# A change to a kernel

A Trainium2 kernel in raw Bass for eight cores. Each change is traced through the code before it is run; then its result is given, and at the end why.

## The inputs

From the reference program:

~~~python
kernel_name = 'mk_perceiver_d1_seqx_r2_5f099f'
~~~

The reference program's inputs, by name, type and shape, before any split over the cores:

~~~text
x: float32 [32, 64, 512]
ctx_512: float32 [32, 512, 256]
L0_xattn_Wq: float32 [512, 512]
L0_xattn_bq: float32 [512]
L0_xattn_Wk: float32 [256, 512]
L0_xattn_bk: float32 [512]
L0_xattn_Wv: float32 [256, 512]
L0_xattn_bv: float32 [512]
L0_attn_Wq: float32 [512, 512]
L0_attn_bq: float32 [512]
L0_attn_gq: float32 [512]
L0_attn_betaq: float32 [512]
L0_attn_Wk: float32 [512, 512]
L0_attn_bk: float32 [512]
L0_attn_gk: float32 [512]
L0_attn_betak: float32 [512]
L0_attn_Wv: float32 [512, 512]
L0_attn_bv: float32 [512]
L0_attn_gv: float32 [512]
L0_attn_betav: float32 [512]
L0_attn_Wfq: float32 [512, 512]
L0_attn_bfq: float32 [512]
L0_attn_Wfk: float32 [512, 512]
L0_attn_bfk: float32 [512]
L0_attn_ga: float32 [512]
L0_attn_ba: float32 [512]
L0_attn_W1: float32 [512, 2048]
L0_attn_b1: float32 [2048]
L0_attn_W2: float32 [2048, 512]
L0_attn_b2: float32 [512]
L0_ffn_gate_w: float32 [512, 8]
L0_ffn_experts: float32 [8, 512, 512]
~~~

## The kernel

This version passes the check below. Parts that the changes do not touch are left out, as marked.

~~~python
import concourse.bass as bass
from concourse import mybir
from contextlib import ExitStack
CORES = 8
B, NQ, D = 32, 64, 512
BC = B // CORES
NK, KD = 512, 256
H, DH = 16, 32
MLP = 2048
E, SLOTS = 8, 8
P = 128
TOK = BC * NQ
T = TOK // P
BPT = P // NQ
DC, CC, KC = D // P, KD // P, NK // P
# ... lines 16 to 21 left out
R = T * E
# ... lines 23 to 37 left out
DENSE = E - GATHERED
U_GATHERED = U_EXP + 2 * DENSE
UNITS = U_EXP + 2 * E
# ... lines 41 to 60 left out
COL_WIDTH = len(COLS) * DC + MLP // P + DC * E
# ... lines 62 to 83 left out
    return SPLIT[:SPLIT.index(u) + 1]
def stage_slot(n):
    return n % STAGES
def in_stage(u):
    return stage_slot(SPLIT.index(u))
def second_half(j):
    return stage_slot(len(SPLIT) + j)
def build(nc, d, out):
    fp32 = mybir.dt.float32
    f32r = mybir.dt.float32r
    bf16 = mybir.dt.bfloat16
    u32 = mybir.dt.uint32
    ALU = mybir.AluOpType
    ACT = mybir.ActivationFunctionType
    AX = mybir.AxisListType.X
    PARTS = ((0, 0), (0, 1), (1, 0))
    ctx = ExitStack()
    with ctx:
        def sb(name, shape, dt=fp32):
            return ctx.enter_context(nc.sbuf_tensor(name, shape, dt))
        def sem(name):
            return ctx.enter_context(nc.semaphore(name))
        cst = sb("cst", [P, CONST_WIDTH])
        c = {n: cst[:, a:b] for n, (a, b) in CONST_COLS.items()}
        rows = sb("rows", [P, len(ROWS), D])
        row = {n: rows[:, i, :] for i, n in enumerate(ROWS)}
        cols = sb("cols", [P, COL_WIDTH])
        col = {n: cols[:, i * DC:(i + 1) * DC] for i, n in enumerate(COLS)}
        b1c = cols[:, len(COLS) * DC:len(COLS) * DC + MLP // P]
        gw = cols[:, len(COLS) * DC + MLP // P:COL_WIDTH].rearrange("p (c e) -> p c e", c=DC)
        res = sb("res", [P, T, D])
        xn = sb("xn", [P, T, D])
        bias_raw = xn[:, :, :].rearrange("p t f -> p (t f)")
        bias = sb("bias", [P, 2 * D], f32r)
        quad_of = sb("quad_of", [P, QUADS, P], f32r)
        idle = sb("idle", [P, 512], bf16)
        probs = sb("probs", [P, T, NK])
        pT = sb("pT", [P, T, KC, P])
        stage = sb("stage", [P, STAGES, UNIT])
        ring = sb("ring", [P, RING, 2, UNIT], f32r)
        xT = sb("xT", [P, 2, DC, TOK], f32r)
        G_SLOTS = 4
        gT = sb("gT", [P, G_SLOTS, 2, 2, TOK], f32r)
        oT = sb("oT", [P, 2, CC, TOK], f32r)
        qT = sb("qT", [P, 2, DC, TOK], f32r)
# ... lines 129 to 135 stand in the diff
        ctxT = area[:, HALF:2 * HALF].rearrange("p (c b k) -> p c b k", c=CC, b=BC)
        W = T * D
        at = [0]
        def place(width):
            at[0] += width
            return area[:, at[0] - width:at[0]]
        qn = place(W).rearrange("p (t f) -> p t f", t=T)
        pqT = qn.rearrange("p t f -> p (t f)").rearrange("p (c q) -> p c q", c=DC)
        kv = place(BC * DC * KVW)
        kn = kv[:, 0:W].rearrange("p (t f) -> p t f", t=T)
        kv = kv.rearrange("p (b c w) -> p b c w", b=BC, c=DC)
        sv = place(T * DC * KVW).rearrange("p (t c w) -> p t c w", t=T, c=DC)
        g32 = place(W).rearrange("p (s f q) -> p s f q", s=2, f=2)
        DENSE_PRODUCTS = DENSE * T
        KEPT = DENSE_PRODUCTS - 4
        kept = area[:, 0:KEPT * D].rearrange("p (n f) -> p n f", n=KEPT)
        held = area[:, KEPT * D:KEPT * D + PARTED * UNIT].rearrange("p (j k f) -> p j k f", j=PARTED, k=2)
        tail_at = KEPT * D + PARTED * UNIT
        wonT = area[:, tail_at:tail_at + 2 * T * P].rearrange("p (g t r) -> p g t r", g=2, t=T)
        routedT = area[:, tail_at + 2 * T * P:tail_at + 2 * T * P + DC * T * ROUTED].rearrange("p (k r) -> p k r", k=DC)
        assert tail_at + 2 * T * P + DC * T * ROUTED <= at[0]
        pk = place(W).rearrange("p (t f) -> p t f", t=T)
        y = pk
        on = place(W).rearrange("p (t f) -> p t f", t=T)
        wcode = on[:, 0, 0:T * P].rearrange("p (t s) -> p t s", t=T)
        wgate = on[:, 1, 0:T * P].rearrange("p (t s) -> p t s", t=T)
        lm = place(TOK)
        picks = lm[:, 0:T * P]
        s0kv = place(BC * DC * HC).rearrange("p (b c h) -> p b c h", b=BC, c=DC)
        aT = sb("aT", [P, CC * TOK])
        o32 = aT[:, :].rearrange("p (t c) -> p t c", t=T)
        aT = aT[:, :].rearrange("p (c q) -> p c q", c=CC)
        minus_half = sb("minus_half", [P, 1])
        amax = sb("amax", [P, T, 1])
        abias = sb("abias", [P, T])
        lsum = sb("lsum", [P, T])
        rl = sb("rl", [P, T])
        pm = sb("pm", [P, T, DC, DH])
        phi0 = sb("phi0", [P, DC])
        zero_key = sb("zero_key", [P, DC, HC])
        lneg = sb("lneg", [P, T, 2])
        lsm = sb("lsm", [P, T, 4])
        s0in = sb("s0in", [P, T, BPT * DC])
        den = sb("den", [P, T, DC, HC])
        gates_pad = sb("gates_pad", [P, DH])
        gates = gates_pad[:, 0:R]
# ... lines 182 to 191 left out
        raw_T = xn.rearrange("p t (c q) -> p t c q", c=DC)
# ... lines 193 to 201 left out
        NORMS = ["x", "x1", "q", "k", "v", "o", "y"]
        bn_all = sb("bn_all", [P, len(NORMS), T, 9])
        bn = {n: bn_all[:, i] for i, n in enumerate(NORMS)}
        mv = {n: sb("mv_" + n, [P, T, 2]) for n in NORMS}
        rstd = {n: sb("rstd_" + n, [P, T]) for n in NORMS}
        banks = ctx.enter_context(nc.psum_tensor("banks", [P, 8, 512], fp32))
        col_inv = banks[:, 1, 2 * R:3 * R]
        row_sum = banks[:, 1, 3 * R:3 * R + T]
        XT_BANKS = {"x": (2, 3), "x1": (2, 3), "o": (6, 4), "y": (6, 7)}
        XT_NTH = {"x": 0, "x1": 1, "o": 2, "y": 3}
        GATE_BANK = 0
        RAW_BANK = 1
# ... lines 214 to 233 left out
        def bank(k):
            return banks[:, k, :]
        def two_banks(k):
            return banks[:, k:k + 2, 0:2 * KVW].rearrange("p a (k w) -> p a k w", k=2)
        def split(ap, n):
            return ap.rearrange("p (a b) -> p a b", a=n)
        def bc(ap, n, shape):
            return ap.unsqueeze(n).broadcast_to(shape)
        def chunks(ap):
            return split(ap, 2)
# ... lines 244 to 265 left out
        rstd_ready = {n: sem("rstd_ready_" + n) for n in NORMS}
# ... lines 267 to 271 left out
        gs_mm, raw_mm, raw_ready, mean_ready = (sem(n) for n in ("gs_mm", "raw_mm", "raw_ready", "mean_ready"))
        xn_added, res_ready = [sem(f"xn_added{t}") for t in range(T)], sem("res_ready")
        xT_mm, xT_hi, xT_lo = sem("xT_mm"), sem("xT_hi"), sem("xT_lo")
# ... lines 275 to 279 left out
        x1_ready, x2_ready = sem("x1_ready"), sem("x2_ready")
# ... lines 281 to 289 left out
        gl_mm, gates_ready = sem("gl_mm"), sem("gates_ready")
# ... lines 291 to 318 left out
        def whole(i, j):
            if i == 0:
                return rows[:, 2 * j:2 * j + 2, :] if j < WHOLE else held[:, j - WHOLE]
            return split(stage[:, second_half(j), :], 2)
# ... lines 323 to 327 left out
        def low(eng, u):
            wait_high(eng, u)
            return eng.tensor_tensor(half(u, 1), stage[:, in_stage(u), :], half(u, 0).bitcast(fp32), ALU.subtract)
        block = ctx.enter_context(nc.Block())
        @block.sync
        def _(sp):
# ... lines 334 to 344 left out
            sp.dma_start(res[:, 0, :], d["x"][0]).then_inc(in_x[0], 16)
            sp.dma_start(res[:, 1, :], d["x"][1]).then_inc(in_x[1], 16)
# ... lines 347 to 353 left out
            for t in range(T):
                part = slice(t * HALF // T, (t + 1) * HALF // T)
                sp.dma_start(area[:, part], d["ctx"][:, part]).then_inc(in_ctx[t], 16)
                if t == 0:
                    sp.dma_start(cst[:, P:LATE], d["consts"][:, P:LATE]).then_inc(in_const, 16)
                    sp.wait_ge(xT_mm, T)
# ... lines 360 to 379 left out
            for n, (t, a, b) in enumerate(SCATTERS):
                part = slice(a * WIDTH, b * WIDTH)
                sp.wait_ge(x3_ready, n + 1)
                sp.dma_start(out[t][:, part], res[:, t, part]).then_inc(out_done, 16)
            sp.wait_ge(out_done, 16 * len(SCATTERS))
        @block.gpsimd
        def _(pool):
            count = [0]
            def edge(ins):
                ins.then_inc(pool_chain, 1)
                count[0] += 1
                return count[0]
            def rsqrt(n, t):
                pool.wait_ge(mv_ready[n], t + 1)
                pool.tensor_tensor(rstd[n][:, t:t + 1], mv[n][:, t, 1:2], minus_half[:, :], ALU.pow)\
                    .then_inc(rstd_ready[n], 1)
# ... lines 396 to 401 left out
            def quads():
                pool.wait_ge(in_const, 16)
                for q in range(QUADS):
                    pool.tensor_scalar(quad_of[:, q, :], c["ones"], c["block_mask"][:, P + q:P + q + 1], None, ALU.mult)\
                        .then_inc(quads_ready, 1)
            def add_norm(t):
                pool.wait_ge(norm_ready["x1"], t + 1)
                pool.tensor_tensor(res[:, t, :], res[:, t, :], xn[:, t, :], ALU.add).then_inc(xn_added[t], 1)
            v = edge(pool.memset(minus_half[:, :], -0.5))
# ... lines 411 to 416 left out
            pool.tensor_tensor(bk_pair[:, :, 1], col["x_bk"], bk_pair[:, :, 0].bitcast(fp32), ALU.subtract).then_inc(vec_pairs, 1)
# ... lines 418 to 425 left out
            def residual(t):
                pool.wait_ge(norm_ready["o"], t + 1)
                pool.wait_ge(xn_added[t], 1)
                pool.tensor_tensor(res[:, t, :], res[:, t, :], on[:, t, :], ALU.add).then_inc(res_ready, 1)
# ... lines 430 to 454 left out
        def _(act):
            done = [0]
            def highs(upto):
                upto = split_upto(min(upto, U_GATHERED - 1))[1:]
                for u in upto[done[0]:]:
# ... lines 460 to 462 left out
                    act.copy(half(u, 0), stage[:, in_stage(u), :]).then_inc(hi_split, 1)
                done[0] = max(done[0], len(upto))
            def high_halves(dst, t, bk, mm, nth, ready):
                act.wait_ge(mm, nth)
                for i in range(2):
                    act.copy(dst[:, 0, 2 * i:2 * i + 2, tile_cols(t)], split(bank(bk), DC)[:, 2 * i:2 * i + 2, :])\
                        .then_inc(ready, 1)
            def norm_high(n, t):
                high_halves(xT, t, XT_BANKS[n][t], xT_mm, XT_NTH[n] * T + t + 1, xT_hi)
# ... lines 472 to 475 left out
            act.copy(bk_pair[:, :, 0], col["x_bk"]).then_inc(vec_high, 1)
# ... lines 477 to 485 left out
            act.copy(aT, banks[:, XK_BANKS, 0:TOK]).then_inc(aT_ready, 1)
# ... lines 487 to 490 left out
            def probs_copy(t):
                act.wait_ge(pT_mm, t + 1)
                act.copy(pT[:, t], split(bank(2 + t), KC)).then_inc(pT_ready, 1)
# ... lines 494 to 497 left out
            def attended_high(t):
                act.wait_ge(oT_mm, t + 1)
                act.copy(oT[:, 0, :, tile_cols(t)], split(bank(2 + t)[:, 0:CC * P], CC)).then_inc(oT_hi, 1)
# ... lines 501 to 539 left out
                    ins = act.activation(halves[:, o, :], halves[:, o, :], ACT.Tanh, bias=col["bfq"][:, f:f + 1])
                ins.then_inc(tanh_q, 1)
                act.wait_ge(tanh_q, u + 1)
                act.activation(pqT[:, 2 * u:2 * u + 2, :], halves, ACT.Identity, bias=1.0).then_inc(pq_ready, 1)
            def second_blocks(t):
                act.wait_ge(kv_mm, t + 1)
                for h in range(HC):
                    act.activation(kv[:, t * BPT + 1, :, h * DH:(h + 1) * DH].rearrange("p (a k) w -> p a k w", a=2),
                                   two_banks(KV_PAIRS[t][1])[:, :, :, h * DH:(h + 1) * DH], ACT.Copy,
                                   scale=c["block_mask"][:, P + h:P + h + 1]).then_inc(kv_block, 1)
            def attended_T(t):
                act.wait_ge(xn_added[t], 1)
                act.wait_ge(xT_mm, XT_NTH["o"] * T + t + 1)
                for i in range(2):
                    act.copy(raw_T[:, t, 2 * i:2 * i + 2], split(bank(XT_BANKS["o"][t]), DC)[:, 2 * i:2 * i + 2]).then_inc(a32_ready, 1)
            queries_high(0)
            highs(12)
            keys_high(0)
            highs(13)
            queries_high(1)
            highs(11)
            probe_exp(0)
            key_features(0)
            keys_high(1)
            highs(U_W1[3])
            query_features(0)
            second_blocks(0)
            probe_exp(1)
            highs(U_W1[3] + 1)
            query_features(1)
            highs(U_W1[3] + 2)
            key_features(1)
            attended_T(0)
            second_blocks(1)
            norm_high("o", 0)
            highs(U_W1[3] + 4)
            attended_T(1)
            norm_high("o", 1)
            highs(STAGES + U_FK + 1)
            for u in range(MLP_UNITS):
                act.wait_ge(unit_mm, finished(U_W1[u]))
                if u >= 2:
                    act.wait_ge(g_ready, u - 1)
                for o in range(2):
                    f = 2 * u + o
                    ins = act.activation(g32[:, u % 2, o, :], bank(H1_BANKS[u % 4])[:, o * TOK:(o + 1) * TOK], ACT.Gelu,
# ... lines 586 to 598 stand in the diff
                wait_expert(act, e, t)
                act.copy(kept[:, n, :], bank(EXPERT_BANKS[n % len(EXPERT_BANKS)])).then_inc(kept_ready, 1)
            for n in range(KEPT):
                keep(n)
            for h, b in enumerate(GATHER_BANKS):
                act.wait_ge(gather_mm, h + 1)
                act.copy(routedT[:, 2 * h:2 * h + 2, :], split(bank(b)[:, 0:2 * T * ROUTED], 2)).then_inc(routedT_ready, 1)
            act.wait_ge(won_mm, 1)
            act.copy(wonT.rearrange("p g t r -> p (g t) r"), split(bank(WON_BANK), 2 * T)).then_inc(wonT_ready, 1)
            for g, b in enumerate(ROUTED_BANKS):
                act.wait_ge(routed_mm, g + 1)
                act.copy(routed[g], bank(b)[:, 0:(D, WIDTH)[g]]).then_inc(routed_ready, 1)
        @block.vector
        def _(dve):
            count = [0]
            def edge(ins):
                ins.then_inc(dve_chain, 1)
                count[0] += 1
                return count[0]
            def after(v):
                dve.wait_ge(dve_chain, v)
            done = [0]
            def lows(upto):
                upto = split_upto(min(upto, U_GATHERED - 1))
                for u in upto[done[0]:]:
                    if u not in POOL_UNITS:
                        low(dve, u).then_inc(lo_dve, 1)
                done[0] = max(done[0], len(upto))
            def stats(n, t, ap):
                after(edge(dve.bn_stats(bn[n][:, t, 0:6], ap)))
                dve.bn_aggr(mv[n][:, t, :], bn[n][:, t, :]).then_inc(mv_ready[n], 1)
            def norm(n, t, out_, in_):
                dve.wait_ge(rstd_ready[n], t + 1)
                dve.tensor_scalar(out_, in_, mv[n][:, t, 0:1], rstd[n][:, t:t + 1], ALU.subtract, ALU.mult)\
                    .then_inc(norm_ready[n], 1)
            def like(vector, ap):
                return split(vector, DC) if len(ap.shape) == 3 else vector
            def centre(n, t, out_, in_, gain):
                dve.wait_ge(in_rows[n], 16)
                dve.wait_ge(mv_ready[n], t + 1)
                return edge(dve.scalar_tensor_tensor(out_, in_, mv[n][:, t, 0:1], like(row[gain], in_), ALU.subtract, ALU.mult))
            def scale(n, t, out_, in_, shift, centred):
                after(centred)
                dve.wait_ge(rstd_ready[n], t + 1)
                dve.scalar_tensor_tensor(out_, in_, rstd[n][:, t:t + 1], like(row[shift], in_), ALU.mult, ALU.add)\
                    .then_inc(norm_ready[n], 1)
            def low_halves(dst, t, bk, hi, nth, ready):
                dve.wait_ge(hi, 2 * nth + 2)
                for i in range(2):
                    dve.tensor_tensor(dst[:, 1, 2 * i:2 * i + 2, tile_cols(t)], split(bank(bk), DC)[:, 2 * i:2 * i + 2, :],
                                      dst[:, 0, 2 * i:2 * i + 2, tile_cols(t)].bitcast(fp32), ALU.subtract)\
                        .then_inc(ready, 1)
            def norm_low(n, t):
                low_halves(xT, t, XT_BANKS[n][t], xT_hi, XT_NTH[n] * T + t, xT_lo)
# ... lines 653 to 655 left out
            after(edge(dve.memset(bn_all[:, :, :, 8:9], D * LN_EPS)))
            for t in range(T):
                dve.wait_ge(in_x[t], 16)
                stats("x", t, res[:, t, :])
            for t in range(T):
                norm("x", t, xn[:, t, :], res[:, t, :])
# ... lines 662 to 666 left out
            for f in range(DC):
                dve.wait_ge(qT_hi, f + 1)
                dve.scalar_tensor_tensor(qT[:, 1, f, :], q_bank(f),
                                         col["x_bq"][:, f:f + 1], qT[:, 0, f, :].bitcast(fp32),
                                         ALU.add, ALU.subtract).then_inc(qT_lo, 1)
            for t in range(T):
# ... lines 673 to 676 left out
                max_done = edge(dve.tensor_reduce(amax[:, t, 0:1], bank(6 + t), AX, ALU.max))
# ... lines 678 to 680 left out
                after(max_done)
                dve.wait_ge(s0_ready, t + 1)
                dve.scalar_tensor_tensor(abias[:, t:t + 1], amax[:, t, 0:1], s0_of[t], s0_of[t],
                                         ALU.add, ALU.subtract, reverse1=True).then_inc(abias_ready, 1)
# ... lines 685 to 688 left out
            dve.tensor_scalar(row_base[:, :], c["block_mask"][:, P + 1:P + 2], float(NQ), None, ALU.mult)
            dve.wait_ge(tanh_0, 1)
            after(edge(dve.tensor_scalar(phi0[:, :], phi0[:, :], 1.0, None, ALU.add)))
            zk_done = edge(dve.tensor_tensor(zero_key[:, :, :], bc(phi0[:, :], 2, [P, DC, HC]),
                                             bc(c["block_mask"][:, P:KVW], 1, [P, DC, HC]), ALU.mult))
            def attended_low(t):
                dve.wait_ge(oT_hi, t + 1)
                dve.tensor_tensor(oT[:, 1, :, tile_cols(t)], split(bank(2 + t)[:, 0:CC * P], CC),
                                  oT[:, 0, :, tile_cols(t)].bitcast(fp32), ALU.subtract).then_inc(oT_lo, 1)
            for i in range(2):
                dve.wait_ge(bias_high, i + 1)
                part = slice(i * D, (i + 1) * D)
                dve.scalar_tensor_tensor(bias[:, part], bias_raw[:, part], c["bias_low"], bias[:, part].bitcast(fp32),
                                         ALU.mult, ALU.add).then_inc(bias_ready, 1)
# ... lines 703 to 709 left out
            dve.tensor_tensor(res[:, 0, :], bank(4), xn[:, 0, :], ALU.add).then_inc(xn_added[0], 1)
            norm_low("x1", 0)
            wait_tile(dve, "x_v", 1)
            dve.tensor_tensor(res[:, 1, :], bank(5), res[:, 1, :], ALU.add).then_inc(x1_ready, 1)
            dve.wait_ge(x1_ready, 1)
            stats("x1", 1, res[:, 1, :])
            norm("x1", 1, xn[:, 1, :], res[:, 1, :])
# ... lines 717 to 727 left out
            def values(t):
                b = split(bank(V_BANKS[t]), DC)
# ... lines 730 to 734 left out
            def probes(t):
                probe = probe_of[t]
                dve.wait_ge(QT_mm, t + 1)
                v = edge(dve.tensor_reduce(probe, bank(QT_BANKS[t]).rearrange("p (c b q) -> p c b q", c=DC, b=BPT),
                                           AX, ALU.add))
                dve.wait_ge(zeroed, 1)
                after(v)
                dve.tensor_tensor(pm[:, t, :, t * BPT * HC:(t + 1) * BPT * HC].rearrange("p c (b h) -> p c b h", b=BPT),
                                  bc(probe, 3, [P, DC, BPT, HC]),
                                  c["probe_mask"].unsqueeze(1).unsqueeze(1).broadcast_to([P, DC, BPT, HC]), ALU.mult)\
                    .then_inc(pm_ready, 1)
            def probe_max(t):
# ... lines 747 to 749 left out
                after(edge(dve.tensor_tensor(lw, lw, c["off_batch"][:, tile_cols(t)], ALU.add)))
                after(edge(dve.tensor_reduce(lneg[:, t, 0:1], lw, AX, ALU.max)))
                dve.tensor_scalar(lneg[:, t, 1:2], lneg[:, t, 0:1], 0.0, -1.0, ALU.max, ALU.mult).then_inc(lm_ready, 1)
            def probe_scores(t):
                lw, s0_exp = logits_of(t)
                dve.wait_ge(exp_ready, t + 1)
                after(edge(dve.tensor_tensor(lsm[:, t, 2:3], lsm[:, t, 0:1], s0_exp, ALU.add)))
                after(edge(dve.reciprocal(lsm[:, t, 3:4], lsm[:, t, 2:3])))
                dve.tensor_scalar(lm[:, tile_cols(t)], lw, lsm[:, t, 3:4], None, ALU.mult)
                mine = slice(t * BPT * DC, (t + 1) * BPT * DC)
                dve.scalar_tensor_tensor(s0in[:, t, :], s0_exp.broadcast_to([P, BPT * DC]), lsm[:, t, 3:4],
                                         c["row_is_bc"][:, mine], ALU.mult, ALU.mult).then_inc(score_ready, 1)
            def weighted_keys(t):
                score, by_batch = scores_of(t)
                dve.wait_ge(ex_mm, t + 1)
                after(zk_done)
                s0_done = edge(dve.tensor_tensor(
                    s0kv[:, t * BPT:(t + 1) * BPT], bc(by_batch.rearrange("p (b c) -> p b c", b=BPT), 3, [P, BPT, DC, HC]),
                    zero_key[:, :, :].unsqueeze(1).broadcast_to([P, BPT, DC, HC]), ALU.mult))
                for i in range(2):
# ... lines 770 to 772 left out
                    dve.scalar_tensor_tensor(by_head, by_head, 1.0, bc(score[:, heads], 2, [P, H // 2, DH]), ALU.add, ALU.mult)\
                        .then_inc(pk_ready, 1)
                return s0_done
            def blocks(t, s0_done):
                dve.wait_ge(kv_mm, t + 1)
                after(s0_done)
                for bt in range(BPT):
# ... lines 780 to 784 left out
                    after(edge(dve.tensor_tensor(sums, sums, s0kv[:, t * BPT + bt].rearrange("p (a k) h -> p a k h", a=2), ALU.add)))
                    dve.tensor_tensor(
                        kv[:, t * BPT + bt, :, first:KVW].rearrange("p (a k) w -> p a k w", a=2), found[:, :, :, first:KVW],
                        c["block_mask"][:, first:KVW].unsqueeze(1).unsqueeze(1).broadcast_to([P, 2, 2, KVW - first]), ALU.mult)\
# ... lines 789 to 791 left out
            def inverses(t):
                dve.wait_ge(nd_mm, t + 1)
                after(edge(dve.tensor_scalar(den[:, t, :, :].rearrange("p (a k) h -> p a k h", a=2),
                                             products(t)[:, :, :, P:KVW], DEN_EPS, None, ALU.add)))
                return edge(dve.reciprocal(den[:, t, :, :], den[:, t, :, :]))
            def attended(t):
                after(inverses(t))
                for a in range(2):
                    v = edge(dve.tensor_tensor(
                        bank(ON_BANKS[t])[:, a * 256:(a + 1) * 256].rearrange("p (k h e) -> p k h e", k=2, h=HC),
                        products(t)[:, a, :, 0:P].rearrange("p k (h e) -> p k h e", h=HC),
                        bc(den[:, t, 2 * a:2 * a + 2, :], 3, [P, 2, HC, DH]), ALU.mult))
                after(v)
# ... lines 805 to 812 left out
            project("k", 0)
            keys(0)
            project("q", 1)
            queries_low(0)
            probes(0)
            queries(1)
            keys_low(0)
            project("k", 1)
            lows(13)
            keys(1)
            probe_max(0)
            queries_low(1)
            project("v", 0)
            probe_scores(0)
            keys_low(1)
            values(0)
            s0_done = weighted_keys(0)
            probes(1)
            project("v", 1)
            values(1)
            probe_max(1)
            blocks(0, s0_done)
            probe_scores(1)
            attended(0)
            centred = attended_centre(0)
            s0_done = weighted_keys(1)
            attended_scale(0, centred)
            blocks(1, s0_done)
            norm_low("o", 0)
            attended(1)
            attended_scale(1, attended_centre(1))
            norm_low("o", 1)
            lows(STAGES + U_FK + 1)
            for u in range(MLP_UNITS):
                dve.wait_ge(g_raw, u + 1)
                if u >= G_SLOTS:
                    dve.wait_ge(unit_mm, U_W2[u - G_SLOTS] + 1)
                after(edge(dve.tensor_copy(gT[:, u % G_SLOTS, 0], g32[:, u % 2])))
                dve.tensor_tensor(gT[:, u % G_SLOTS, 1], g32[:, u % 2], gT[:, u % G_SLOTS, 0].bitcast(fp32), ALU.subtract)\
                    .then_inc(g_ready, 1)
                lows(splittable(U_W1[u] - (u < EARLY)))
            def x2(t):
                wait_tile(dve, "w2", t)
                dve.wait_ge(res_ready, t + 1)
                dve.tensor_tensor(res[:, t, :], bank(2 + t), res[:, t, :], ALU.add).then_inc(x2_ready, 1)
                dve.wait_ge(x2_ready, t + 1)
# ... lines 859 to 886 stand in the diff
                dve.wait_ge(cs_mm, r + 1)
                after(edge(dve.reciprocal(col_inv, bank(1)[:, 0:R])))
                after(edge(dve.tensor_tensor(gates[:, :], gates[:, :], col_inv, ALU.mult)))
                after(edge(dve.tensor_reduce(row_sum, split(gates[:, :], T), AX, ALU.add)))
                after(edge(dve.reciprocal(row_sum, row_sum)))
                dve.tensor_tensor(split(gates[:, :], T), split(gates[:, :], T), bc(row_sum, 2, [P, T, E]), ALU.mult)\
                    .then_inc(sink_done, 1)
                if r == 1:
                    norm_low("y", 1)
            dve.wait_ge(gates_mm, 1)
            by_expert_row = bank(GATE_BANK)[0:RB, 0:NQ]
            after(edge(dve.max(top_v[0:RB], by_expert_row)))
            after(edge(dve.max_index(top_i[0:RB], top_v[0:RB], by_expert_row)))
            after(edge(dve.tensor_scalar(top_f[0:RB], top_i[0:RB], row_base[0:RB], None, ALU.add)))
            dve.tensor_tensor(picks[0:RB].rearrange("p (r b s) -> p r b s", r=R, b=BPT),
                              top_f[0:RB].unsqueeze(1).unsqueeze(1).broadcast_to([RB, R, BPT, SLOTS]),
                              bc(by_row, 3, [RB, R, BPT, SLOTS]), ALU.mult).then_inc(picks_ready, 1)
            dve.wait_ge(picks_mm, 1)
            slots = split(bank(1)[:, 0:T * P], T)
            dve.tensor_scalar(chosen, slots[:, :, DENSE * BS:E * BS], c["token_id"], None, ALU.is_equal).then_inc(chosen_ready, 1)
            after(edge(dve.scalar_tensor_tensor(wcode, slots, c["token_id"], bc(c["slot_code"], 1, [P, T, P]),
                                                ALU.is_equal, ALU.mult)))
            after(edge(dve.tensor_reduce(best[:, 0, :], wcode, AX, ALU.max)))
            after(edge(dve.tensor_scalar(best[:, 1, :], best[:, 0, :], 0.5, None, ALU.max)))
            after(edge(dve.tensor_tensor(wcode, wcode, bc(best[:, 1, :], 2, [P, T, P]), ALU.is_equal)))
            dve.wait_ge(won_zeroed, 1)
            by_slot = split(gates[:, :], T)
            for t in range(T):
                dve.tensor_tensor(won[:, 0, t, :].rearrange("p (e t s) -> p e t s", e=WHOLE, t=T)[:, :, t, :],
                                  split(wcode[:, t, DENSE * BS:(DENSE + WHOLE) * BS], WHOLE),
                                  bc(by_slot[:, t, DENSE:DENSE + WHOLE], 2, [P, WHOLE, BS]), ALU.mult).then_inc(won_ready, 1)
                dve.tensor_tensor(won[:, 1, t, :].rearrange("p (n e t s) -> p n e t s", n=PIECES, e=PARTED, t=T)[:, :, :, t, :],
                                  bc(split(wcode[:, t, (DENSE + WHOLE) * BS:E * BS], PARTED), 1, [P, PIECES, PARTED, BS]),
                                  by_slot[:, t, DENSE + WHOLE:E].unsqueeze(1).unsqueeze(3).broadcast_to([P, PIECES, PARTED, BS]),
                                  ALU.mult).then_inc(won_ready, 1)
            by_expert = [w.rearrange("p t (e s) -> p (t e) s", e=E) for w in (wgate, wcode)]
            after(edge(dve.tensor_tensor(by_expert[0], by_expert[1], bc(gates[:, :], 2, [P, R, BS]), ALU.mult)))
            after(edge(dve.tensor_reduce(gate_of[:, :], by_expert[0], AX, ALU.add)))
            last = {}
            for i, n in enumerate(ADD_ORDER):
                e, t = EXPERT_ORDER[n]
                if n < KEPT:
                    dve.wait_ge(kept_ready, n + 1)
                    product = kept[:, n, :]
                else:
                    wait_expert(dve, e, t)
# ... lines 933 to 935 left out
                dve.scalar_tensor_tensor(res[:, t, :], product, gate_of[:, t * E + e:t * E + e + 1], res[:, t, :],
                                         ALU.mult, ALU.add).then_inc(added, 1)
                last[t] = i + 1
            for n, (t, a, b) in enumerate(SCATTERS):
                part = split(res[:, t, a * WIDTH:b * WIDTH], b - a)
# ... lines 941 to 944 left out
        def _(pe):
# ... lines 946 to 949 left out
            def transposes(bk, in_, n):
                for k in range(n):
                    ins = pe.transpose(bank(bk)[:, k * P:(k + 1) * P], in_(k), ident)
                return ins
# ... lines 954 to 999 left out
                    if i == 0:
                        between()
                if t == 0:
                    ins.then_inc(tile0_mm, 1)
            def norm_transposes(n, t, bk, src, mm):
                pe.wait_ge(norm_ready[n], t + 1)
                transposes(bk, lambda k: src[:, t, k * P:(k + 1) * P], DC).then_inc(mm, 1)
            def x_transposes(n, t, src):
                norm_transposes(n, t, XT_BANKS[n][t], src, xT_mm)
            def half_ready(n, t, i, l=1):
                pe.wait_ge(xT_lo if l == 1 else xT_hi, 2 * (XT_NTH[n] * T + t) + i + 1)
            def both_ready(n):
                def ready(l, k):
                    if k % 2 == 0:
                        half_ready(n, T - 1, k // 2, l)
                return ready
            pe.wait_ge(idle_ready, 1)
            def load_up(n, bk=7):
                for _ in range(n):
                    pe.matmul(bank(bk), res[:, 0, 0:P], res[:, 0, :], start=True, stop=True)
            keep_clock(8)
            pe.wait_ge(in_x[0], 16)
            load_up(1)
            pe.wait_ge(in_ident, 16)
            pe.matmul(bank(4), ident, res[:, 0, :], start=True, stop=False)
            for t in range(T):
                x_transposes("x", t, xn)
            load_up(1)
            for u in range(2):
                stationary(U_XQ + u, [q_bank(2 * u + o) for o in range(2)], xT, both_ready("x") if u == 0 else lambda l, k: None,
                           BY_PART if u == 0 else BY_OUTPUT)
            def by_key_bias(t):
                for k in range(DC):
                    for l in range(2):
                        ins = pe.matmul(bank(S0_BANKS[t])[:, 0:2], qT[:, l, k, tile_cols(t)], bk_pair[:, k, :],
                                        start=(k == 0 and l == 0), stop=(k == DC - 1 and l == 1))
                ins.then_inc(s0_mm, 1)
            stationary(U_XK, [banks[:, XK_BANKS][:, o, 0:TOK] for o in range(2)], qT, lambda l, k: pe.wait_ge((qT_hi, qT_lo)[l], k + 1), BY_INPUT)
            pe.wait_ge(vec_pairs, 1)
            by_key_bias(0)
            pe.wait_ge(in_ctxT, 16)
            pe.wait_ge(aT_ready, 1)
            for t in range(T):
                for k in range(CC):
                    for bt in range(BPT):
                        b = t * BPT + bt
# ... lines 1046 to 1052 stand in the diff
            def probs_context(t, chunks=range(KC)):
                pe.wait_ge(in_ctx[t], 16)
                pe.wait_ge(pT_ready, t + 1)
                for k in chunks:
                    for bt in range(BPT):
                        ins = pe.matmul(bank(t)[bt * NQ:(bt + 1) * NQ, 0:KD], pT[:, t, k, bt * NQ:(bt + 1) * NQ],
                                        ctxs[:, t * BPT + bt, k, :], start=(k == 0), stop=(k == KC - 1))
                if k == KC - 1:
                    ins.then_inc(pv_mm, 1)
            def attended_transposes(t):
                pe.wait_ge(o_ready, t + 1)
                transposes(2 + t, lambda k: o32[:, t, k * P:(k + 1) * P], CC).then_inc(oT_mm, 1)
            def attended_values(t):
                moving(U_XV, bank(4 + t), lambda l, k: oT[:, l, k, tile_cols(t)],
# ... lines 1067 to 1072 stand in the diff
            attended_transposes(0)
            add_bias(bank(5), "x_bv")
            probs_context(1, range(KC // 2))
            attended_values(0)
            probs_context(1, range(KC // 2, KC))
            add_bias(bank(Q_BANKS[0]), "bq")
            attended_transposes(1)
            add_bias(bank(K_BANKS[0]), "bk")
            add_bias(bank(V_BANKS[0]), "bv")
            x_transposes("x1", 0, xn)
            attended_values(1)
            pe.wait_ge(xn_added[0], 1)
            add_bias(bank(Q_BANKS[1]), "bq")
            def query_transposes(t):
                norm_transposes("q", t, QT_BANKS[t], qn, QT_mm)
            def key_transposes(t):
                norm_transposes("k", t, KT_BANKS[t], kn, KT_mm)
            def probe_logits(t):
                pe.wait_ge(pm_ready, t + 1)
                pe.wait_ge(KT_lo, 2 * (t + 1))
                lw, _ = logits_of(t)
                for l in range(2):
                    for k in range(DC):
                        ins = pe.matmul(lw[k * DH:(k + 1) * DH, :], pm[:, t, k, :], kT[:, l, k, tile_cols(t)].bitcast(fp32),
                                        start=(l == 0), stop=(l == 1))
                ins.then_inc(lg_mm, 1)
            def token_scores(t):
                pe.wait_ge(score_ready, t + 1)
                score, by_batch = scores_of(t)
                pe.matmul(score, lm[:, tile_cols(t)], c["head_of_row"], start=True, stop=True)
                pe.matmul(by_batch, c["row_to_feature"], s0in[:, t, :], start=True, stop=True).then_inc(ex_mm, 1)
            def key_features(t, within=lambda k: None):
                if t == 1:
                    pe.wait_ge(pq_ready, 1)
                projection(U_FK, t, FK_BANKS, kT, "bfk", ready=lambda l, i: pe.wait_ge((KT_hi, KT_lo)[l], 2 * t + i + 1),
                           within=within)
            def query_features(u):
                if u == 1:
                    pe.wait_ge(KT_lo, 2 * T)
                stationary(U_FQ + u, chunks_of(FQ_BANKS[u]), qT, lambda l, k: pe.wait_ge((QT_hi, QT_lo)[l], 2 + k // 2 + 1))
            def keys_by_values(t):
                pe.wait_ge(ones_set, 1)
                pe.wait_ge(norm_ready["v"], t + 1)
                if t == 1:
                    pe.wait_ge(pq_ready, 2)
                for k in range(DC):
# ... lines 1119 to 1136 left out
            def early_up(u, t):
                wait_unit(pe, U_W1[u])
                for o in range(2):
                    for k in range(DC):
# ... lines 1141 to 1143 left out
                        ins = pe.matmul(bank(H1_BANKS[u])[:, o * TOK + t * P:o * TOK + (t + 1) * P],
                                        native(U_W1[u])[:, at:at + P], raw_T[:, t, k, :],
# ... lines 1146 to 1150 left out
            projection(U_K, 0, K_BANKS, xT, between=lambda: x_transposes("x1", 1, xn))
            projection(U_Q, 1, Q_BANKS, xT, ready=lambda l, i: half_ready("x1", 1, i, l))
            query_transposes(0)
            projection(U_K, 1, K_BANKS, xT, "bk")
            key_transposes(0)
            projection(U_V, 0, V_BANKS, xT)
            query_transposes(1)
            probe_logits(0)
            key_features(0)
            key_transposes(1)
            projection(U_V, 1, V_BANKS, xT)
            token_scores(0)
            query_features(0)
            keys_by_values(0)
            probe_logits(1)
            query_features(1)
            by_queries(0, 0)
            token_scores(1)
            key_features(1, within=lambda k: by_queries(0, 1) if k == 1 else None)
            keep_clock(4, 6)
            keys_by_values(1)
            x_transposes("o", 0, on)
            early_up(0, 0)
            for u in range(2):
                by_queries(1, u)
            for u in range(1, EARLY):
                early_up(u, 0)
            pe.wait_ge(mv_ready["o"], T)
            add_bias(bank(2), "b2")
            x_transposes("o", 1, on)
            add_bias(bank(3), "b2")
            for u in range(EARLY):
                early_up(u, 1)
            def down(u, t, between=lambda k: None):
                last = u == MLP_UNITS - 1
                ins = moving(U_W2[u], bank(2 + t), lambda l, k: gT[:, u % G_SLOTS, l, k, tile_cols(t)], last=last, between=between)
                if t == T - 1:
                    ins.then_inc(unit_mm, 1)
                elif last:
                    ins.then_inc(tile0_mm, 1)
            for what, u in MLP_ORDER[EARLY:-SKEW]:
                if what == "w1":
                    if u >= 4:
                        pe.wait_ge(g_raw, u - 3)
                    stationary(U_W1[u], chunks_of(H1_BANKS[u % 4]), xT,
                               lambda l, k: half_ready("o", T - 1, k // 2, l) if k % 2 == 0 else None)
                else:
# ... lines 1198 to 1206 stand in the diff
                    ins = pe.matmul(bank(GATE_BANK)[:, t * E:(t + 1) * E], raw_T[:, t, k, :], gw[:, k, :],
                                    start=(k == 0), stop=(k == DC - 1))
                ins.then_inc(gl_mm, 1)
            for u in range(MLP_UNITS - SKEW, MLP_UNITS):
                pe.wait_ge(g_ready, u + 1)
                down(u, 0)
# ... lines 1213 to 1230 stand in the diff
                    x_transposes("y", 1, y)
                if rest == 0 and 0 <= r < SINKHORN_ROUNDS:
                    if r == 0:
                        pe.wait_ge(gates_ready, 1)
                    else:
                        pe.wait_ge(sink_done, r)
                    pe.matmul(bank(1)[:, 0:R], c["same_batch"], gates[:, :], start=True, stop=True).then_inc(cs_mm, 1)
                if n == LAST_ROUND + 6:
                    pe.wait_ge(sink_done, SINKHORN_ROUNDS)
                    for b in range(BPT):
                        ins = pe.matmul(bank(GATE_BANK)[b * DH:(b + 1) * DH, 0:NQ], gates_pad[:, :], ident[:, b * NQ:(b + 1) * NQ],
                                        start=True, stop=True)
                    ins.then_inc(gates_mm, 1)
                if n == LAST_ROUND + 14:
                    pe.wait_ge(picks_ready, 1)
                    pe.matmul(bank(1)[:, 0:T * P], c["ones"][0:RB, :], picks[0:RB, :], start=True, stop=True).then_inc(picks_mm, 1)
            def dense(n, i):
                e, t = EXPERT_ORDER[n]
                if i == 0 and n >= len(EXPERT_BANKS):
                    pe.wait_ge(kept_ready, n - len(EXPERT_BANKS) + 1)
                ins = moving(U_EXP + 2 * e + i, bank(EXPERT_BANKS[n % len(EXPERT_BANKS)]),
                             lambda l, k: xT[:, l, 2 * i + k, tile_cols(t)],
                             first=(i == 0), last=(i == 1), between=lambda k: routing(12 * n + 6 * i + k),
                             ready=lambda l: half_ready("y", t, i, l))
                if t == T - 1:
                    ins.then_inc(unit_mm, 1)
                elif i == 1:
                    ins.then_inc(tile0_mm, 1)
            for n in range(DENSE_PRODUCTS):
                for i in range(2):
                    dense(n, i)
            pe.wait_ge(chosen_ready, 1)
            for h, b in enumerate(GATHER_BANKS):
                by_slots = bank(b)[:, 0:2 * T * ROUTED].rearrange("p (k e t s) -> p k e t s", k=2, e=GATHERED, t=T)
                for t in range(T):
                    for k in range(2):
                        at = (2 * h + k) * P
                        ins = pe.matmul(by_slots[:, k, :, t, :], y[:, t, at:at + P], split(chosen[:, t, :], GATHERED),
                                        start=True, stop=True)
                ins.then_inc(gather_mm, 1)
            S = T * BS
            def slots_of(j, k):
                return routedT[:, k, j * S:(j + 1) * S]
            for i in range(2):
                pe.wait_ge(routedT_ready, i + 1)
# ... lines 1276 to 1309 left out
def constants():
# ... lines 1311 to 1328 left out
    put("slot_code", (p % SLOTS * E + p // BS + 1)[None, :])
# ... lines 1330 to 1333 left out
def kernel(**inputs):
# ... lines 1335 to 1348 left out
    experts = [moving(a["L0_ffn_experts"][e]) for e in range(E)]
    units += [half for e in range(DENSE) for half in experts[e]]
    units += [experts[e][i] for i in range(2) for e in range(DENSE, E)]
# ... lines 1352 to 1356 left out
    gate = a["L0_ffn_gate_w"].reshape(DC, P, E).transpose(1, 0, 2).reshape(P, DC * E)
# ... lines 1358 to 1365 left out
    for core in range(CORES):
# ... lines 1367 to 1379 left out
~~~

## The check

Each version is built for the chip and then run in the instruction-level simulator with its race detector on. The run must end, and the outputs must be finite and agree with the reference within bounds. A version can fail by a data race, a semaphore race, a deadlock, NaN or inf, wrong values, a read of memory that it has not written, or a refusal by the build. The simulator fills memory that was never written with NaN and refuses most reads of bytes that still belong to an earlier tile.

## Change 1, to the kernel above

~~~diff
--- before.py
+++ after.py
@@ -129,7 +129,7 @@
         kT = sb("kT", [P, 2, DC, TOK], f32r)
         bk_pair = sb("bk_pair", [P, DC, 2], f32r)
         gate_sum = sb("gate_sum", [P, E])
-        mean_part = sb("mean_part", [P, T, E])
+        mean_part = sb("mean_part", [P, E])
         area = sb("area", [P, 2 * BC * NK * CC])
         HALF = BC * NK * CC
         ctxs = area[:, 0:HALF].rearrange("p (b k c) -> p b k c", b=BC, k=KC)
@@ -586,13 +586,11 @@
                                          bias=b1c[:, f:f + 1])
                 ins.then_inc(g_raw, 1)
                 highs(splittable(U_W1[u] - (u < EARLY)))
-            def raw_copy(t):
-                act.wait_ge(raw_mm, t + 1)
-                act.copy(raw_T[:, t], split(bank(RAW_BANK), DC)).then_inc(raw_ready, 1)
-            raw_copy(0)
             highs(U_GATHERED - 1)
             norm_high("y", 0)
-            raw_copy(1)
+            act.copy(raw_T[:, 0], split(bank(XT_BANKS["y"][0]), DC)).then_inc(raw_ready, 1)
+            act.wait_ge(raw_mm, 1)
+            act.copy(raw_T[:, 1], split(bank(RAW_BANK), DC)).then_inc(raw_ready, 1)
             norm_high("y", 1)
             def keep(n):
                 e, t = EXPERT_ORDER[n]
@@ -859,28 +857,26 @@
                 stats("y", t, res[:, t, :])
             def y_norm(t):
                 norm("y", t, y[:, t, :], res[:, t, :])
-            def gate_mean(t):
-                dve.wait_ge(rstd_ready["y"], t + 1)
-                dve.tensor_scalar(mean_part[:, t, :], gate_sum[:, :], mv["y"][:, t, 0:1], rstd["y"][:, t:t + 1], ALU.mult, ALU.mult)\
+            def gate_values():
+                dve.wait_ge(rstd_ready["y"], T)
+                dve.tensor_scalar(mean_part[:, :], gate_sum[:, :], mv["y"][:, 1, 0:1], rstd["y"][:, 1:2], ALU.mult, ALU.mult)\
                     .then_inc(mean_ready, 1)
-            def gate_values(t):
-                dve.wait_ge(mean_ready, t + 1)
-                dve.wait_ge(gl_mm, t + 1)
-                return edge(dve.scalar_tensor_tensor(gates[:, t * E:(t + 1) * E], bank(GATE_BANK)[:, t * E:(t + 1) * E],
-                                                     rstd["y"][:, t:t + 1], mean_part[:, t, :], ALU.mult, ALU.subtract))
+                dve.wait_ge(gl_mm, 1)
+                dve.tensor_copy(gates[:, 0:E], bank(GATE_BANK)[:, 0:E])
+                dve.wait_ge(mean_ready, 1)
+                dve.wait_ge(gl_mm, T)
+                return edge(dve.scalar_tensor_tensor(gates[:, E:T * E], bank(GATE_BANK)[:, E:T * E],
+                                                     rstd["y"][:, 1:2], mean_part[:, :], ALU.mult, ALU.subtract))
             dve.wait_ge(gs_mm, 1)
             after(edge(dve.tensor_reduce(gate_sum[:, :], bank(GATE_BANK)[:, T * E:(T + DC) * E].rearrange("p (c e) -> p e c", c=DC),
                                          AX, ALU.add)))
             x2(0)
             y_norm(0)
-            gate_mean(0)
             lows(U_GATHERED - 2)
-            gate_values(0)
             lows(U_GATHERED - 1)
             norm_low("y", 0)
             x2(1)
-            gate_mean(1)
-            after(gate_values(1))
+            after(gate_values())
             dve.tensor_scalar(gates[:, :], gates[:, :], GATE_MIN, None, ALU.max).then_inc(gates_ready, 1)
             y_norm(1)
             for r in range(SINKHORN_ROUNDS):
@@ -1046,7 +1042,6 @@
                         ins = pe.matmul(bank(6 + t)[bt * NQ:(bt + 1) * NQ, :], aT[:, k, b * NQ:(b + 1) * NQ], ctxT[:, k, b, :],
                                         start=(k == 0), stop=(k == CC - 1))
                 ins.then_inc(sc_mm, 1)
-            by_key_bias(1)
             def probs_transposes(t):
                 pe.wait_ge(probs_ready, t + 1)
                 transposes(2 + t, lambda k: probs[:, t, k * P:(k + 1) * P], KC).then_inc(pT_mm, 1)
@@ -1067,6 +1062,7 @@
                        ready=lambda l: pe.wait_ge((oT_hi, oT_lo)[l], t + 1))\
                     .then_inc(unit_mm if t == T - 1 else tile0_mm, 1)
             probs_transposes(0)
+            by_key_bias(1)
             probs_context(0)
             probs_transposes(1)
             add_bias(bank(4), "x_bv", first=False)
@@ -1198,9 +1194,9 @@
                     pe.wait_ge(g_ready, u + 1)
                     for t in range(T):
                         down(u, t)
-            def raw_transposes(t):
-                pe.wait_ge(x2_ready, t + 1)
-                transposes(RAW_BANK, lambda k: res[:, t, k * P:(k + 1) * P], DC).then_inc(raw_mm, 1)
+            def raw_transposes():
+                pe.wait_ge(x2_ready, T)
+                transposes(RAW_BANK, lambda k: res[:, 1, k * P:(k + 1) * P], DC).then_inc(raw_mm, 1)
             def gate_logits(t):
                 pe.wait_ge(raw_ready, t + 1)
                 for k in range(DC):
@@ -1213,18 +1209,17 @@
             pe.matmul(bank(GATE_BANK)[:, T * E:(T + DC) * E], c["ones"], gw.rearrange("p c e -> p (c e)"), start=True, stop=True)\
                 .then_inc(gs_mm, 1)
             for n, u in enumerate(range(MLP_UNITS - SKEW, MLP_UNITS)):
-                if n == 1:
-                    raw_transposes(0)
                 if n == 2:
-                    gate_logits(0)
                     x_transposes("y", 0, y)
                 down(u, 1)
             FIRST_ROUND, PER_ROUND = 11, 6
             LAST_ROUND = FIRST_ROUND + PER_ROUND * (SINKHORN_ROUNDS - 1)
             def routing(n):
                 r, rest = divmod(n - FIRST_ROUND, PER_ROUND)
+                if n == 3:
+                    gate_logits(0)
                 if n == 5:
-                    raw_transposes(1)
+                    raw_transposes()
                 if n == 8:
                     gate_logits(1)
                 if n == FIRST_ROUND + 3:
~~~

### Trace

1. The hunks, in order.
- `mean_part` shrinks from `[P, T, E]` to `[P, E]`.
- ACT: `raw_copy(0)` and `raw_copy(1)` go. `raw_T[:, 0]` is now copied from `XT_BANKS["y"][0]` (bank 6) after `norm_high("y", 0)`; `raw_T[:, 1]` still comes from bank 1, after `raw_mm >= 1`.
- DVE: `gate_mean(t)` and `gate_values(t)` become one `gate_values()`. Tile 0 is a plain `tensor_copy` from bank 0; only tile 1 gets the rstd and mean correction. The call follows `x2(1)`.
- PE: `by_key_bias(1)` moves behind `probs_transposes(0)`.
- PE: `raw_transposes` handles tile 1 only.
- PE: the raw transposes at `n == 1` go; `gate_logits(0)` moves from the down loop to `routing(3)`; tile 1's transposes stay at `routing(5)` and its logits at `routing(8)`.

2. `mean_part`. The single write uses `mv["y"][:, 1, 0:1]` and `rstd["y"][:, 1:2]`; the single read waits on `mean_ready >= 1`. Both use `[P, E]` with E = 8. The visible accesses match the new shape.

3. Is tile 0's arithmetic the same? Before, the logit was rstd·(x·gw) − mean·rstd·sum(gw). Now bank 6 holds the transpose of `y` for tile 0, already (x − mean)·rstd, so its product with `gw` is the same quantity up to rounding. Copying `bank(GATE_BANK)[:, 0:E]` with no correction is right. Tile 1 keeps raw `res[:, 1]` and the correction, over columns E:T*E = 8:16. The values agree.

4. Semaphore counts. `raw_mm` rises once, and ACT waits for 1. `raw_ready` reaches 1 after the bank 6 copy and 2 after the bank 1 copy, matching `raw_ready >= t + 1`. `gl_mm` reaches 1 and 2, and DVE waits for 1, then T = 2. `mean_ready` reaches 1. These visible counts close.

5. Deadlock at the end? PE issues `x_transposes("y", 0, y)` at `n == 2`, giving `xT_mm` = 3·2+1 = 7. ACT's `norm_high("y", 0)` waits for 7 and the raw copy follows. PE reaches `routing(3)` inside dense(0, 0), whose moving operand needs the tile 0 halves; DVE makes the low ones in `norm_low("y", 0)` before `x2(1)`. Then `routing(5)` waits `x2_ready >= 2`, which `x2(1)` gives before `gate_values()`. ACT passes `raw_mm >= 1`, PE computes tile 1's logits, and DVE passes `gl_mm >= 2`. `y_norm(1)` is later than this on DVE, as before. No visible cycle.

6. `by_key_bias(1)` now follows `pe.wait_ge(probs_ready, 1)`. Can `probs_ready` 1 need `s0_mm` 2? DVE's `abias` for tile 0 needs only `s0_ready` 1, and tile 1 needs 2. The producers of `s0_ready` and `probs_ready`, and `S0_BANKS`, are left out. The printed lines show a per-tile chain and no cycle, so nothing more can be claimed.

7. `raw_T[:, 0]` lies in `xn`. Its earlier PE reads are `early_up(u, 0)`, issued long before the y transposes. PE matmuls complete in program order, so `xT_mm >= 7` covers those reads before ACT overwrites. `gate_logits(0)` then reads after `raw_ready` 1. That reuse closes.

8. Can an expert product overwrite bank 6 before the raw copy has read it? `EXPERT_BANKS` is left out. Products from n = 1 on come after the `raw_ready >= 1` wait inside product 0. Only product 0 itself in bank 6 could collide, and this cannot be decided.

9. Who else reads bank 6 during the raw copy? ACT's `norm_high("y", 0)` makes two copies with `.then_inc(ready, 1)`, bringing `xT_hi` to 14. Next on ACT is `act.copy(raw_T[:, 0], split(bank(XT_BANKS["y"][0]), DC))`, a read of all of bank 6. DVE's `norm_low("y", 0)` waits `dve.wait_ge(hi, 2 * nth + 2)`, which is 2·6+2 = 14, then reads `split(bank(bk), DC)` with bk = 6.
Reaching 14 releases DVE exactly when ACT is free to start the raw copy. The DVE read waits for nothing after the raw copy, and the raw copy waits for nothing from DVE. The Trainium skill, on PSUM bank collisions, counts ScalarE reads against VectorE reads of one bank and quadrant as a collision. For tile "o" the order differs: `attended_T(0)` reads its bank before `norm_high("o", 0)` signals DVE, so there the wait on `xT_hi` covers both ACT reads. The suspicion stands.

10. Bank 0. DVE runs `dve.wait_ge(gl_mm, 1)` and then `dve.tensor_copy(gates[:, 0:E], bank(GATE_BANK)[:, 0:E])`. PE's `gate_logits(1)` writes `bank(GATE_BANK)[:, 8:16]` once `raw_ready` is 2. The chain to that is `x2_ready` 2, raw transposes, `raw_mm`, ACT copy. `x2_ready` 2 comes from the add in `x2(1)`, earlier than the DVE copy, which also waits behind the statistics, Pool's rstd and the `mean_part` operation. Nothing makes PE wait for the DVE copy.
The bytes are disjoint (columns 0:8 and 8:16), but bank and partitions are the same. The previous version issued `gate_values(0)` on DVE before `x2(1)`, so `x2_ready` 2 ordered its bank read before tile 1's logits. That protection went with the move. This is a PE write against a DVE read.

11. The gate-sum read of bank 0 stays ordered. `after(edge(dve.tensor_reduce(gate_sum...)))` completes before `x2(0)`, and `gate_logits(0)` depends on y tile 0.

12. `tensor_copy` into `gates[:, 0:E]` has no increment of its own. The next reader of `gates` waits on the chain value of the later `scalar_tensor_tensor` on the same strict FIFO queue, whose completion follows the copy's. The existing `lm` write before `score_ready` has the same form. No separate fault is shown.

13. Operands. `scalar_tensor_tensor` has one PSUM tensor input, an SBUF tensor and a `[P, 1]` pointer scalar, which is legal. ACT reading PSUM into SBUF is legal.

14. Weighing. Values, counts and visible waits hold. Two same-bank pairs lack an order: ACT's raw copy against DVE's `norm_low("y", 0)` in bank 6, met first, and PE's `gate_logits(1)` against DVE's copy in bank 0. Neither touches bytes the other writes, so a test by bytes alone would let both through. Treated by bank, as the chip's rule does, they are conflicts. The forecast is a PSUM bank conflict, with real doubt over how strictly the check applies it.

Verdict before the run: it fails with a data race (chance of passing: 45 in 100).

### Result

The version failed with a data race.

~~~text
PsumBankConflict: PSUM bank conflict (core 0): DVE READ(banks) and the earlier Activation READ(banks) both use PSUM bank 6, partitions 0-31, and nothing orders them: the earlier instruction is Activation instruction #114 and engine DVE is only synchronized with Activation instructions through #113.
Prior Instruction I-472 : ACT TensorCopy out=[dt.float32@xn_set:[[1024, 128], [1, 512]]] in=[dt.float32@banks_set+3072:[[4096, 128], [1, 512]]]  update:S[raw_ready]++1
Current Instruction I-842 : DVE TensorTensor wait:S[xT_hi]>=14 out=[dt.float32r@xT_set+1024:[[2048, 128], [256, 2], [1, 128]]] in=[dt.float32@banks_set+3072:[[4096, 128], [1, 256]], dt.float32@xT_set:[[2048, 128], [256, 2], [1, 128]]] op=AluOpType.subtract  update:S[xT_lo]++1
~~~

## Trying a fix

Step 9 found this: I-472 is the `raw_T[:, 0]` copy, Activation #114; I-842 is `norm_low("y", 0)`, released by `xT_hi` 14 at #113. The copy must precede `norm_high("y", 0)`. Step 10's bank 0 pair also needs PE to wait for DVE's copy.

~~~diff
--- before.py
+++ after.py
@@ -588,6 +588,7 @@
                 highs(splittable(U_W1[u] - (u < EARLY)))
             highs(U_GATHERED - 1)
+            act.wait_ge(xT_mm, XT_NTH["y"] * T + 1)
+            act.copy(raw_T[:, 0], split(bank(XT_BANKS["y"][0]), DC)).then_inc(raw_ready, 1)
             norm_high("y", 0)
-            act.copy(raw_T[:, 0], split(bank(XT_BANKS["y"][0]), DC)).then_inc(raw_ready, 1)
             act.wait_ge(raw_mm, 1)
             act.copy(raw_T[:, 1], split(bank(RAW_BANK), DC)).then_inc(raw_ready, 1)
@@ -863,6 +864,6 @@
                     .then_inc(mean_ready, 1)
                 dve.wait_ge(gl_mm, 1)
-                dve.tensor_copy(gates[:, 0:E], bank(GATE_BANK)[:, 0:E])
-                dve.wait_ge(mean_ready, 1)
+                dve.tensor_copy(gates[:, 0:E], bank(GATE_BANK)[:, 0:E]).then_inc(mean_ready, 1)
+                dve.wait_ge(mean_ready, 2)
                 dve.wait_ge(gl_mm, T)
                 return edge(dve.scalar_tensor_tensor(gates[:, E:T * E], bank(GATE_BANK)[:, E:T * E],
@@ -1222,4 +1223,5 @@
                     raw_transposes()
                 if n == 8:
+                    pe.wait_ge(mean_ready, 2)
                     gate_logits(1)
                 if n == FIRST_ROUND + 3:
~~~

With the copy ahead of both high halves, `xT_hi` 14 covers every Activation read of bank 6. `mean_ready` 2 holds `gate_logits(1)` until DVE has read bank 0. DVE's copy needs `gl_mm` 1 from `routing(3)` and `x2(1)`, both ahead of `routing(8)`, so no cycle appears. The main risk is a fault in left-out lines, such as the banks around the moved `by_key_bias(1)`; that is smaller than the evidence for the repair. Chance of passing: 88 in 100.

The patched version passed the check.

The run confirms that the patched program passes; it was not run on a chip, and no run tested the bank 0 hunks alone. The patch cures the bank 6 race. It gives up the overlap of the raw copy with DVE's low halves, and PE now waits for DVE before `gate_logits(1)`. "covers every Activation read of bank 6" holds only for reads issued up to that count, among them the three for tile 0 of `y`; `keep` reads `EXPERT_BANKS` later, and those are left out. "The copy must precede `norm_high("y", 0)`" is stricter than the rule: a raw copy that stayed behind it and waited for DVE's `xT_lo` count of 14 would be ordered too.

## Why change 1 failed

The rule that decides is the one the message and the Trainium skill's page "PSUM — Partial Sum Buffer" give: two engines may not use one PSUM bank and quadrant at once, reads included. Before the change the raw copies read bank 1 through `RAW_BANK`, so no raw copy read bank 6 after `norm_high("y", 0)` had signalled DVE.

On a chip, overlap would raise `PSUM_COLLISION`, and colliding reads mostly return wrong data; the skill page measured ScalarE read against VectorE read. The two reads are released together, so overlap is likely (not run).

The trace in hindsight. The forecast was right, and step 9 decided it. One detail of step 5 is wrong: the tile 0 halves of `xT` are the stationary operand of dense(0, 0), since the product has tokens on its partitions, and the expert's weights are the moving one. The wait on the halves, and so the step's conclusion, is unchanged.

Step 10's second conflict, in bank 0, is not named by the message, which reports one pair only; it rests on the printed code. The patched version does not have it: the `tensor_copy` of `gates[:, 0:E]` raises `mean_ready` to 2, and PE waits for that before `gate_logits(1)`. The result settles step 14's doubt for two reads: the check judges them by bank.

Steps 6 and 8 rested on left-out lines (`S0_BANKS`, the `s0_ready` producers, `EXPERT_BANKS`). The patched version keeps the placement of `by_key_bias(1)` and of `gate_logits(0)`. With the raw copy ahead of `norm_high("y", 0)`, the waits of product 0 on the tile 0 halves of `xT` likely cover that copy too, which would close step 8's case; how `moving` uses `ready` is left out.

To carry over. When a copy is redirected to a PSUM bank that another engine also reads, check that a wait orders the two accesses: either the semaphore releasing that engine is raised after the new read, or the new read waits until that engine has finished with the bank. When a bank read moves later on its engine, check what still orders it against the next PE write to that bank.
